# A change to a kernel

A Trainium2 kernel in raw Bass for eight cores. Each change is traced through the code before it is run; then its result is given, and at the end why.

## The inputs

From the reference program:

~~~python
kernel_name = 'mk_seq_preln_d1_jaxref_2048_46e308'
~~~

The reference program's inputs, by name, type and shape, before any split over the cores:

~~~text
L0_attn_x: float32 [4, 4096, 2048]
L0_attn_Wq: float32 [2048, 2048]
L0_attn_Wk: float32 [2048, 2048]
L0_attn_Wv: float32 [2048, 2048]
L0_attn_Wo: float32 [2048, 2048]
L0_attn_norm_w: float32 [2048]
L0_ffn_gate_w: float32 [8, 2048]
L0_ffn_w1: float32 [8, 1024, 2048]
L0_ffn_w2: float32 [8, 2048, 1024]
L0_ffn_w3: float32 [8, 1024, 2048]
L0_ffn_ws1: float32 [1024, 2048]
L0_ffn_ws2: float32 [2048, 1024]
L0_ffn_ws3: float32 [1024, 2048]
~~~

## The kernel

This version passes the check below. Parts that the changes do not touch are left out, as marked.

~~~python
import numpy as np
import concourse.bass as bass
import concourse.mybir as mybir
from concourse.bass_utils import run_bass_kernel_spmd
from concourse.alu_op_type import AluOpType as OP
F32 = mybir.dt.float32
BF16 = mybir.dt.bfloat16
I32 = mybir.dt.int32
U32 = mybir.dt.uint32
AF = mybir.ActivationFunctionType
AX = mybir.AxisListType
D = 2048
H = 16
TOK = 2048
PRE = 384
NG = 80
CAP = 640
NX = 8
SLOTS = NX * CAP
EPS_LN = 1e-5
EPS_RMS = 4e-6
FAR = 65536.0
SMALL = 2.0 ** -32
BACK = 2.0 ** 64
SB0 = 16512
BLOCKS = [(8, 8, [(0, 512), (512, 512)])]
BLOCKS += [(e, CAP // 128, [(0, 256), (256, CAP - 256)]) for e in range(NX)]
BLOCKS += [(8, 8, [(0, 512), (512, 512)])]
NB = len(BLOCKS)
WIDTHS = (256, 304, CAP - 256)
HN = {}
YN = {}
_h = _y = 0
for _b, (_e, _nt, _sp) in enumerate(BLOCKS):
    for _ic in range(8):
        for _s in range(len(_sp)):
            _h += 1
            HN[_b, _ic, _s] = _h
    for _t in range(_nt):
        for _d in range(4):
            _y += 1
            YN[_b, _t, _d] = _y
NRING = 18
NACC = 10
ABUF = [0, 1, 2, 3, 4, 0, 1, 2] + [3, 4, 0, 1, 2, 5] + [3, 4, 0, 1, 2, 5] + [6, 7, 8, 9]
AUSE = [ABUF[:_a].count(ABUF[_a]) for _a in range(24)]
MIXES = ((), (0,), (1, 2), (3,), (4, 5), (6,), (7, 8), (9,))
QH = [(g % 2, g // 2) for g in range(32)] + [(g // 16, g % 16) for g in range(32, NG)]
ON, PO, PH, TC = [], [], [], []
_at = {}
_on = _tc = 0
for _g, (_q, _h) in enumerate(QH):
    PO.append(_at.get("own"))
    PH.append(_at.get(_h))
    TC.append(_tc)
    _tc += 4 if _q else 3
    if _q:
        _on += 1
        _at["own"] = _g
    ON.append(_on)
    _at[_h] = _g
VU = [(0, 0), (1, 0)]
VAT = {}
for _g, (_q, _h) in enumerate(QH):
    _u = None
    if _q == 0 and _h % 2 == 1 and _h < 15:
        _u = (0, _h // 2 + 1)
    elif _q and _h % 2 == 0 and _h < 14:
        _u = (_q, _h // 2 + 1)
    elif 0 < _q < 4 and _h == 14:
        _u = (_q + 1, 0)
    if _u:
# ... lines 73 to 78 stand in the diff
    return TC[g] + n + 1
def own(g):
    return ON[g]
def w_index(g):
    return g // 2 if g < 32 else g - 16
def v_index(q, j):
    return j if q < 2 else (q - 1) * 8 + j
def wo_count(q, tt, dg):
    return (q - 1) * 16 + tt * 4 + dg + 1
def ln_index(q, i):
    return i if q == 0 else 3 + (q - 1) * 4 + i
class Kernel:
    def __init__(self):
        nc = self.nc = bass.Bass("TRN2", target_bir_lowering=False)
        din = lambda n, s: nc.dram_tensor(n, s, F32, kind="ExternalInput").ap()
        self.x_own = din("x_own", [TOK, D])
        self.x_pre = din("x_pre", [PRE, D])
        self.wq_t = din("wq_t", [H, 128, D])
        self.wk_t = din("wk_t", [H, 128, D])
        self.wv_t = din("wv_t", [8, 128, 16 * 256])
        self.wo_t = din("wo_t", [16, 128, D])
        self.nw_t = din("nw_t", [128, 16])
        self.gw_t = din("gw_t", [128, 128])
        self.w1_t = din("w1_t", [9, 8, 128, D])
        self.w3_t = din("w3_t", [9, 8, 128, D])
        self.w2_t = din("w2_t", [9, 8, 128, D])
        self.out = nc.dram_tensor("out", [TOK, D], F32, kind="ExternalOutput").ap()
        dint = lambda n, s, dt: nc.dram_tensor(n, s, dt, kind="Internal").ap()
        self.y1d = dint("y1d", [TOK, D], F32)
        self.x2d = dint("x2d", [16, 128, D], BF16)
        self.xs = dint("xs", [SLOTS, D], BF16)
        self.eo = dint("eo", [SLOTS, D], BF16)
        at = lambda n, s, dt, o: nc.alloc_sbuf_tensor_at(n, s, dt, offset=SB0 + o)
        self.xT = [at("xT%d" % i, [128, 16, 512], BF16, i * 16384) for i in range(2)]
        self.wo = at("wo", [128, 16, D], BF16, 32768)
        self.xp = [at("xp%d" % i, [128, D], BF16, 32768 + 4096 * i) for i in range(7)]
        self.xpT = at("xpT", [128, 16, PRE], BF16, 98304)
        self.vp = [at("vp%d" % i, [128, 3, 256], BF16, 110592 + 1536 * i) for i in range(2)]
        self.y1 = [at("y1_%d" % i, [128, D], F32, 98304 + i * 8192) for i in range(2)]
        self.x2T = at("x2T", [128, D], BF16, 114688)
        self.ob = at("ob", [128, 16, 512], BF16, 118784)
        o = 135168
        self.wk = [at("wk%d" % i, [128, D], BF16, o + 4096 * i) for i in range(2)]
        self.wq = [at("wq%d" % i, [128, D], BF16, o + 8192 + 4096 * i) for i in range(2)]
        self.wv = at("wv", [128, 4096], BF16, o + 16384)
        self.v = [at("v%d" % i, [128, 4, 256], BF16, o + 24576 + 2048 * i) for i in range(2)]
        self.T = at("T", [128, 16, 128], F32, o + 28672)
        self.th = at("th", [128, 512], BF16, o + 36864)
        self.AB = at("AB", [128, 1040], F32, o + 37888)
        self.FW = at("FW", [128, 1040], F32, o + 42048)
        self.kd = at("kd", [128, 512], BF16, o + 46208)
        self.kT = at("kT", [128, 512], BF16, o + 47232)
        self.qt = [at("qt%d" % i, [128, 512], BF16, o + 48256 + 1024 * i) for i in range(2)]
        self.scb = at("scb", [128, 512], BF16, o + 50304)
        self.sq = at("sq", [128, 512], BF16, o + 51328)
        self.Sp = at("Sp", [128, 512], BF16, o + 52352)
        self.Tt = at("Tt", [128, 3, 128], F32, o + 53376)
        self.xb = at("xb", [128, D], BF16, o + 54912)
        self.xn2 = [at("xn2_%d" % i, [128, D], BF16, o + 59008 + 4096 * i) for i in range(3)]
        self.ramp = at("ramp", [128, 128], F32, o + 36864)
        o = 206464
        self.iden = at("iden", [128, 128], BF16, o)
        self.mask = at("mask", [128, 128], BF16, o + 256)
        self.tri = at("tri", [128, 128], BF16, o + 512)
        self.ones = at("ones", [128, 128], BF16, o + 768)
        self.rst = at("rst", [128, 1040], BF16, o + 1024)
        self.nw = at("nw", [128, 16], F32, o + 3104)
# ... lines 146 to 211 left out
        self.d_wo = sem("d_wo")
# ... lines 213 to 320 left out
    def take8(self, t, key, freed):
# ... lines 322 to 324 left out
        elif self.first8[r]:
# ... lines 326 to 330 left out
    def pe_ln(self, t, q, i, src):
        L = ln_index(q, i)
        t.wait_ge(self.v_xn1, L + 1)
        for hf in range(2):
            b = self.take(t, ("ln", L, hf), (self.a_ln, 2 * L + hf + 1))
            for k in range(8):
                ins = t.transpose(self.pbf(b)[:, k * 128:(k + 1) * 128],
                                  src[:, (8 * hf + k) * 128:(8 * hf + k + 1) * 128], self.iden[:, :])
            ins.then_inc(self.t_ln, 1)
# ... lines 340 to 343 left out
    def pe_k(self, t, g):
# ... lines 345 to 347 left out
        t.wait_ge(self.a_ln, 2 * (ln_index(q, 3 if q else 2) + 1))
# ... lines 349 to 364 left out
    def pe_v(self, t, q, j, a):
        n = VN[q, j]
        nt = 4 if q else 3
        t.wait_ge(self.a_ln, 2 * (ln_index(q, nt - 1) + 1))
        b = self.take(t, ("v", n, a), (self.a_v, 2 * n + a + 1))
        for i in range(2 * a, min(2 * a + 2, nt)):
            for k in range(16):
                if a == 0 and i == 0 and k % 8 == 0:
                    t.wait_ge(self.d_wv[k // 8], 16 * (v_index(q, j) + 1))
                ins = t.matmul(self.ps[:, b, (i % 2) * 256:(i % 2 + 1) * 256],
                               self.x_of(q)[:, k, i * 128:(i + 1) * 128],
                               self.wv[:, k * 256:(k + 1) * 256], start=(k == 0), stop=(k == 15))
        ins.then_inc(self.t_v, 1)
    def pe_wo(self, t, q, tt, dg, f0=0, f1=16):
        if f0 == 0:
            t.wait_ge(self.d_wo, 256)
            t.wait_ge(self.a_sq, 16 * (q - 1) + f1)
            self.take(t, ("wo", q, tt, dg), (self.v_y1, wo_count(q, tt, dg)))
        b = self.bank["wo", q, tt, dg]
        for f in range(f0, f1):
            ins = t.matmul(self.ps[:, b, :], self.ob[:, f, tt * 128:(tt + 1) * 128],
                           self.wo[:, f, dg * 512:(dg + 1) * 512], start=(f == 0), stop=(f == 15))
# ... lines 387 to 423 left out
    def pe_left(self, t, q, step, take):
# ... lines 425 to 427 left out
        elif step == 2:
            self.pe_x2(t, n0 + 3, take)
        elif step == 3:
            self.pe_rank(t, n0 + 2, take)
            self.pe_gate(t, n0 + 3, take)
        elif step == 6:
            self.pe_rank(t, n0 + 3, take)
    def pe_ss(self, t, g):
        t.wait_ge(self.a_sq, own(g))
        q, h = QH[g]
        if h == 0 and q > 1:
            t.wait_ge(self.a_rc, q - 1)
        for i in range(4):
            ins = t.matmul(self.ps[:, 7, i:i + 1], self.sq[:, i * 128:(i + 1) * 128], self.ones[:, 0:1],
                           start=(h == 0 and i == 0), stop=(h == 15), skip_group_check=True)
        ins.then_inc(self.t_ss, 1)
    def pe_kt(self, t, g):
        t.wait_ge(self.v_kd, g + 1)
        if g:
            t.wait_ge(self.a_kT, g)
        for i in range(4 if QH[g][0] else 3):
            ins = t.transpose(self.pbf(4)[:, i * 128:(i + 1) * 128],
                              self.kd[:, i * 128:(i + 1) * 128], self.iden[:, :])
        ins.then_inc(self.t_kT, 1)
    def pe_sc(self, t, g):
        t.wait_ge(self.v_qt, own(g))
        if own(g) > 1:
            t.wait_ge(self.v_mask, own(g) - 1)
        for i in range(4):
            c = i * 128
            ins = t.matmul(self.ps[:, 3, c:c + 128], self.kd[:, c:c + 128],
                           self.qt[ON[g] % 2][:, c:c + 128], start=True, stop=True)
        ins.then_inc(self.t_sc, 1)
    def pe_u(self, t, g):
        q, h = QH[g]
        vt = self.v_of(q, h // 2)
        vc = (h % 2) * 128
        t.wait_ge(self.a_kT, g + 1)
        t.wait_ge(self.a_v, 2 * VN[q, h // 2] + 2)
        if g:
            t.wait_ge(self.v_T, TC[g])
        for i in range(4 if q else 3):
            ins = t.matmul(self.ps[:, 5, i * 128:(i + 1) * 128], self.kT[:, i * 128:(i + 1) * 128],
                           vt[:, i, vc:vc + 128], start=True, stop=True)
        ins.then_inc(self.t_u, 1)
    def pe_o(self, t, g):
        q, h = QH[g]
        vt = self.v_of(q, h // 2)
        vc = (h % 2) * 128
        t.wait_ge(self.v_mask, own(g))
        t.wait_ge(self.a_sp, 4 * own(g))
        if own(g) > 1:
            t.wait_ge(self.a_sq, own(g) - 1)
        for i in range(4):
            c = i * 128
            t.matmul(self.ps[:, 6, c:c + 128], vt[:, i, vc:vc + 128], self.scb[:, c:c + 128],
                     start=True, stop=False)
            ins = t.matmul(self.ps[:, 6, c:c + 128], self.Sp[:, c:c + 128],
                           self.qt[ON[g] % 2][:, c:c + 128], start=False, stop=True)
        ins.then_inc(self.t_o, 1)
    def pe_program(self, t):
        t.wait_ge(self.v_cst, 1)
        for i in range(3):
            self.pe_ln(t, 0, i, self.xp[i])
        for a in range(2):
            self.pe_v(t, 0, 0, a)
        for i in range(4):
            self.pe_ln(t, 1, i, self.xp[3 + i])
        self.pe_k(t, 0)
        for a in range(2):
            self.pe_v(t, 1, 0, a)
        for g in range(31):
# ... lines 500 to 511 stand in the diff
                self.pe_q(t, g + 1, 0)
                self.pe_kt(t, g)
                self.pe_q(t, g + 1, 1)
# ... lines 515 to 523 stand in the diff
                self.pe_k(t, g + 1)
            else:
                self.pe_wo(t, 4, 0, 0, 0, 14)
            if g > 31:
                self.pe_o(t, g - 1)
            if g - 1 in VAT and g > 32:
                self.pe_v(t, VAT[g - 1][0], VAT[g - 1][1], 1)
            self.pe_kt(t, g)
            if g == 31:
# ... lines 533 to 540 stand in the diff
            if g == NG - 1:
                self.pe_wo(t, 4, 0, 1, 0, 14)
            self.pe_u(t, g)
            if g + 1 < NG:
                self.pe_q(t, g + 1, 1)
            if g > 31:
                self.pe_ss(t, g - 1)
            if g in VAT:
                self.pe_v(t, VAT[g][0], VAT[g][1], 0)
            if h == 0 and q >= 2:
                self.pe_wo_block(t, q - 1)
        self.pe_wo(t, 4, 0, 2, 0, 7)
        self.pe_o(t, NG - 1)
        self.pe_wo(t, 4, 0, 2, 7, 14)
        self.pe_ss(t, NG - 1)
        self.pe_wo_block(t, 4)
        self.pe_ffn(t)
        t.wait_ge(self.v_flag, 1)
        r = t.value_load(self.flag[0:1, 0:1])
        with t.If(r > CAP):
            self.pe_general(t)
    def pe_xg(self, t, e):
        for j in range(5):
            n = 5 * e + j
            t.wait_ge(self.d_xst[j], 16 * (e + 1))
            for hf in range(2):
                b = self.take8(t, ("xg", n, hf), (self.v_xg if hf else self.a_xg, n + 1))
                for k in range(8):
                    ins = t.transpose(self.pbf(b)[:, k * 128:(k + 1) * 128],
                                      self.xst[j][:, (8 * hf + k) * 128:(8 * hf + k + 1) * 128],
                                      self.iden[:, :])
            ins.then_inc(self.t_xg, 1)
    def pe_ffn(self, t):
        nf = len(self.free)
        self.late = [r % 3 for r in range(nf - 3, nf)]
        self.first8 = [(self.v_mask, 64), (self.a_kT, NG), (self.v_T, t_count(NG - 1, 3)),
                       (self.a_sq, 64), (self.a_rc, 4)] + self.free[nf - 3:]
        self.free8 = []
        for b in range(NB):
            if 0 < b < NB - 1:
                self.count = count[b - 1]
            self.pe_hidden(t, b, BLOCKS[b][2])
            if b == 0:
                t.wait_ge(self.v_flag, 1)
                count = [t.value_load(self.rows[0:1, e:e + 1]) for e in range(NX)]
            if b < NX:
                self.pe_xg(t, b)
            self.pe_down(t, b)
            if 0 < b < NB - 1:
                mark = len(self.free8)
                with t.If(count[b - 1] > 512):
                    self.pe_fifth(t, b, True)
                last = self.free8[mark:]
                del self.free8[mark:]
                with t.Else():
                    self.pe_fifth(t, b, False)
                self.free8[mark:] = last
    def pe_hidden(self, t, b, splits):
        if 0 < b < NB - 1:
            t.wait_ge(self.a_xg, 5 * b)
            t.wait_ge(self.v_xg, 5 * b)
        for ic in range(8):
            for wh in range(2):
                c = 24 * b + 2 * ic + wh
                t.wait_ge(self.d_wr[c % NRING], 16 * (c // NRING + 1))
                for s, (off, w) in enumerate(splits):
                    n = HN[b, ic, s]
# ... lines 608 to 621 left out
                    for k in range(16):
                        if b == 0:
                            rhs = self.s0x[s][:, :, k * 128:(k + 1) * 128]
                        elif b < NB - 1:
# ... lines 626 to 648 left out
    def pe_y(self, t, b, tt, dg):
# ... lines 650 to 652 left out
        elif b < NB - 1:
# ... lines 654 to 707 left out
    def act_rs1(self, a, L):
        a.wait_ge(self.v_ag1, L + 1)
        a.activation(self.mv1[:, 2:3], self.mv1[:, 1:2], AF.Ln, bias=EPS_LN).then_inc(self.a_tmp, 1)
        self.na_tmp += 1
        a.wait_ge(self.a_tmp, self.na_tmp)
        a.activation(self.mv1[:, 3:4], self.mv1[:, 2:3], AF.Exp, scale=-0.5).then_inc(self.a_rs1, 1)
# ... lines 714 to 719 left out
    def act_ln(self, a, q, i):
        L = ln_index(q, i)
        for hf in range(2):
            a.wait_ge(self.t_ln, 2 * L + hf + 1)
            b = self.bank["ln", L, hf]
            a.copy(self.x_of(q)[:, 8 * hf:8 * hf + 8, i * 128:(i + 1) * 128],
                   self.pbf(b).rearrange("p (k t) -> p k t", t=128)).then_inc(self.a_ln, 1)
    def act_v(self, a, q, j, p):
        n = VN[q, j]
        nt = 4 if q else 3
        if p == 0 and q == 0 and j >= 2:
            a.wait_ge(self.t_u, 2 * (2 * j - 3) + 1)
        elif p == 0 and q and v_index(q, j) >= 2:
            a.wait_ge(self.t_o, 2 * v_index(q, j) - 2)
        a.wait_ge(self.t_v, 2 * n + p + 1)
        m = min(2, nt - 2 * p)
        a.copy(self.v_of(q, j)[:, 2 * p:2 * p + m, :],
               self.ps[:, self.bank["v", n, p], 0:256 * m].rearrange("p (i e) -> p i e", e=256)
               ).then_inc(self.a_v, 1)
# ... lines 739 to 788 left out
            a.copy(self.x2T[:, 1024 * hf:1024 * (hf + 1)],
                   self.pbf(self.bank["x2", n, hf])).then_inc(self.a_x2, 1)
    def act_ex(self, a, n):
        a.wait_ge(self.v_mx, n + 1)
        if n:
            a.wait_ge(self.v_idx, n)
        a.activation(self.ex[:, :], self.mx[:, :], AF.Exp, bias=self.rt[:, 0:1],
                     accum_out=self.rt[:, 1:2]).then_inc(self.a_ex, 1)
    def act_kt(self, a, g):
        w = 512 if QH[g][0] else 384
        a.wait_ge(self.t_kT, g + 1)
        if g:
            a.wait_ge(self.t_u, g)
        a.copy(self.kT[:, 0:w], self.pbf(4)[:, 0:w]).then_inc(self.a_kT, 1)
    def act_sp(self, a, g):
        h = QH[g][1]
        a.wait_ge(self.v_Gs, g + 1)
        a.wait_ge(self.v_T, t_count(PH[g], 3 if QH[PH[g]][0] else 2))
        if own(g) > 1:
            a.wait_ge(self.t_o, own(g) - 1)
        for i in range(4):
            if i:
                a.wait_ge(self.v_T, t_count(g, i - 1))
            src = self.Tt[:, i - 1, :] if i else self.T[:, h, :]
            a.mul(self.Sp[:, i * 128:(i + 1) * 128], src, self.Gs[:, g % 2, i:i + 1]).then_inc(self.a_sp, 1)
    def act_thq(self, a, g):
        a.wait_ge(self.t_q, own(g))
        a.wait_ge(self.a_w, g + 1)
        a.activation(self.th[:, :], self.ps[:, self.bank["q", g], :], AF.Tanh,
                     scale=0.5).then_inc(self.a_thq, 1)
    def act_wo_block(self, a, q):
        n0 = 4 * (q - 1)
        self.act_rcol(a, q)
        for tt in range(4):
            if tt >= 1:
                self.act_rs2(a, n0 + tt - 1)
            if tt >= 2:
                self.act_ex(a, n0 + tt - 2)
            if tt >= 1:
                self.act_x2(a, n0 + tt - 1)
        self.act_rs2(a, n0 + 3)
    def act_program(self, a):
        self.na_tmp = 0
        a.wait_ge(self.v_cst, 1)
        self.act_rs0(a, 0)
        self.act_rs0(a, 1)
        self.act_ln(a, 0, 0)
        self.act_rs0(a, 2)
        self.act_ln(a, 0, 1)
        self.act_ln(a, 0, 2)
        self.act_rs0(a, 3)
        self.act_rs0(a, 4)
        for p in range(2):
            self.act_v(a, 0, 0, p)
        self.act_rs0(a, 5)
        self.act_ln(a, 1, 0)
        self.act_rs0(a, 6)
        for i in range(1, 4):
            self.act_ln(a, 1, i)
        self.act_th1(a, 0)
        a.wait_ge(self.v_cst, 2)
        self.act_gates(a, 0)
        for p in range(2):
            self.act_v(a, 1, 0, p)
        a.wait_ge(self.d_cst, 32)
        for g in range(31):
            q, h = QH[g]
# ... lines 856 to 864 stand in the diff
                self.act_kt(a, g)
# ... lines 866 to 874 stand in the diff
            q, h = QH[g]
            if g + 1 < NG:
                self.act_th1(a, g + 1)
            if g - 1 in VAT and g > 32:
                self.act_gates(a, g + 1)
                self.act_ob(a, g - 1)
                self.act_v(a, VAT[g - 1][0], VAT[g - 1][1], 1)
                self.act_kt(a, g)
            else:
                self.act_kt(a, g)
                if g + 1 < NG:
                    self.act_gates(a, g + 1)
                if g > 31:
# ... lines 888 to 904 stand in the diff
        self.act_wo_block(a, 4)
        self.act_ffn(a)
        a.wait_ge(self.v_flag, 1)
        r = a.value_load(self.flag[0:1, 0:1])
        with a.If(r > CAP):
            a.wait_ge(self.f_go, 1)
            for n in range(8 * 4 * NX):
                a.wait_ge(self.f_h, n + 1)
                if n:
                    a.wait_ge(self.f_gd, n)
                a.activation(self.fs[:, :], self.ps[:, 0, :], AF.Silu).then_inc(self.f_sil, 1)
    def act_ffn(self, a):
        for b, (e, nt, splits) in enumerate(BLOCKS):
            for ic in range(8):
                for s, (off, w) in enumerate(splits):
                    n = HN[b, ic, s]
                    a.wait_ge(self.t_h, n)
                    if n > 2:
                        a.wait_ge(self.v_g, n - 2)
                    a.activation(self.sil[n % 2][:, 0:w], self.ps[:, self.bank[0, b, ic, s], 0:w],
                                 AF.Silu).then_inc(self.a_sil, 1)
                if b == 0 and ic == 0:
                    self.act_x2(a, 15)
                if b == 0 and ic < 2:
                    self.act_ex(a, 14 + ic)
            if b < NX:
                for j in range(5):
                    n = 5 * b + j
                    a.wait_ge(self.t_xg, n + 1)
                    a.copy(self.xg[b % 2][:, 0:8, j * 128:(j + 1) * 128],
                           self.pbf(self.bank["xg", n, 0]).rearrange("p (k t) -> p k t", t=128)
                           ).then_inc(self.a_xg, 1)
            if 0 < b < NB - 1:
                for tt in range(nt):
                    m = (b - 1) * 5 + tt
                    if m >= 2:
                        a.wait_ge(self.d_eo[m % 2], 16 * (m // 2))
                    for dg in (0, 2):
                        a.wait_ge(self.t_y, YN[b, tt, dg])
                        a.copy(self.eos[m % 2][:, dg * 512:(dg + 1) * 512],
                               self.ps[:, self.bank["y", b, tt, dg], :]).then_inc(self.a_eo, 1)
    def dve_stats(self, v, L, src):
        for j in range(4):
            ins = v.bn_stats(self.st1[:, 6 * j:6 * j + 6], src[:, 512 * j:512 * (j + 1)])
        ins.then_inc(self.v_tmp, 1)
        self.nv_tmp += 1
        v.wait_ge(self.v_tmp, self.nv_tmp)
        v.bn_aggr(self.mv1[:, 0:2], self.st1[:, :]).then_inc(self.v_ag1, 1)
    def dve_stats1(self, v, L):
        v.wait_ge(self.d_xb, 16 * (L - 6))
        v.wait_ge(self.v_xn1, L)
        self.dve_stats(v, L, self.xb)
    def dve_norm(self, v, L, src):
        v.wait_ge(self.a_rs1, L + 1)
        v.wait_ge(self.v_ag1, L + 1)
        v.tensor_scalar(src[:, :], src[:, :], self.mv1[:, 0:1], self.mv1[:, 3:4],
                        OP.subtract, OP.mult).then_inc(self.v_xn1, 1)
    def dve_gates(self, v, g):
        nt = 4 if QH[g][0] else 3
        v.wait_ge(self.a_w, g + 1)
        f = self.groups(self.AB, 1, nt)
        w = self.groups(self.AB, 261, nt)
        v.tensor_scalar(f, f, 0.5, 0.5, OP.mult, OP.add)
        v.tensor_single_scalar(w, w, 1.0, OP.add).then_inc(self.v_f2, 1)
    def dve_chain(self, v, g):
        q, h = QH[g]
# ... lines 971 to 1115 left out
    def dve_left(self, v, q, step):
# ... lines 1117 to 1119 left out
        elif step in (3, 6):
            self.dve_place(v, n0 + 1 + step // 3)
    def dve_wo_block(self, v, q):
        n0 = 4 * (q - 1)
        v.wait_ge(self.a_rc, q)
        for tt in range(4):
# ... lines 1126 to 1128 left out
            for dg in range(4):
# ... lines 1130 to 1135 left out
                v.scalar_tensor_tensor(y[:, sl], self.ps[:, self.bank["wo", q, tt, dg], :],
# ... lines 1137 to 1161 left out
    def dve_clear(self, v):
        v.memset(self.ones[:, :], 1.0)
        v.memset(self.rst[:, :], 0.0)
        v.memset(self.AB[:, :], 0.0).then_inc(self.v_tmp, 1)
        self.nv_tmp += 1
        v.wait_ge(self.v_tmp, self.nv_tmp)
        v.memset(self.part(self.rst, 0, [[65, 16]]), SMALL)
        v.memset(self.ql[:, 0, :], 0.0)
        v.memset(self.cnt[:, :], 0.0)
        v.memset(self.T[:, :, :], 0.0).then_inc(self.v_cst, 1)
    def dve_stats0(self, v, L):
        v.wait_ge(self.d_xp[L], 16)
        if L:
            v.wait_ge(self.v_ag1, L)
        for j in range(4):
            ins = v.bn_stats(self.st1[:, 6 * j:6 * j + 6], self.xp[L][:, 512 * j:512 * (j + 1)])
        ins.then_inc(self.v_tmp, 1)
        self.nv_tmp += 1
        v.wait_ge(self.v_tmp, self.nv_tmp)
        v.bn_aggr(self.mvp[:, L, 0:2], self.st1[:, :]).then_inc(self.v_ag1, 1)
    def dve_norm0(self, v, L):
        v.wait_ge(self.a_rs1, L + 1)
        v.tensor_scalar(self.xp[L][:, :], self.xp[L][:, :], self.mvp[:, L, 0:1], self.mvp[:, L, 3:4],
                        OP.subtract, OP.mult).then_inc(self.v_xn1, 1)
    def dve_program(self, v):
        self.nv_tmp = 0
        self.dve_consts(v)
        self.dve_clear(v)
        self.dve_stats0(v, 0)
        self.dve_stats0(v, 1)
        self.dve_norm0(v, 0)
        self.dve_stats0(v, 2)
        self.dve_norm0(v, 1)
        self.dve_norm0(v, 2)
        self.dve_stats0(v, 3)
        self.dve_stats0(v, 4)
        self.dve_norm0(v, 3)
        self.dve_stats0(v, 5)
        self.dve_norm0(v, 4)
        self.dve_stats0(v, 6)
        self.dve_norm0(v, 5)
        self.dve_norm0(v, 6)
        v.wait_ge(self.v_cst, 2)
        self.dve_gates(v, 0)
        self.dve_chain(v, 0)
        self.dve_G(v, 0)
        v.memset(self.x2T[:, :], 0.0).then_inc(self.v_cst, 1)
        for g in range(31):
            q, h = QH[g]
            if q:
                if h in (1, 5, 9, 13):
                    self.dve_norm(v, ln_index(2, h // 4), self.xb)
                self.dve_mask(v, g)
                self.dve_gates(v, g + 1)
                self.dve_chain(v, g + 1)
                self.dve_G(v, g + 1)
                if h in (0, 4, 8, 12):
                    self.dve_stats1(v, ln_index(2, h // 4))
            else:
                if g:
                    self.dve_state(v, g - 1)
                self.dve_gates(v, g + 1)
                self.dve_chain(v, g + 1)
                self.dve_q(v, g + 1)
                self.dve_G(v, g + 1)
                self.dve_state(v, g)
# ... lines 1228 to 1235 stand in the diff
                self.dve_lg(v, n0 + 2 + h // 3)
            if g + 1 < NG:
                self.dve_gates(v, g + 1)
            self.dve_mask(v, g)
            self.dve_state(v, g)
            if g + 1 < NG:
# ... lines 1242 to 1249 stand in the diff
                self.dve_wo_block(v, q - 1)
        self.dve_wo_block(v, 4)
        self.dve_ffn(v)
        v.wait_ge(self.v_flag, 1)
        r = v.value_load(self.flag[0:1, 0:1])
        with v.If(r > CAP):
            self.dve_general(v)
    def dve_mix(self, v, T):
        b, u = ABUF[8 + T], AUSE[8 + T]
        y = self.acc[b]
        g1, g2 = self.gg[T % 3]
        v.wait_ge(self.d_acc[b], 16 * (u + 1))
        v.wait_ge(self.d_gg[T % 3], 32 * (T // 3 + 1))
        v.scalar_tensor_tensor(y[:, :], g1[:, :], self.wts[:, T, 0:1], y[:, :], OP.mult,
                               OP.add).then_inc(self.v_tmp, 1)
        self.nv_tmp += 1
        v.wait_ge(self.v_tmp, self.nv_tmp)
        v.scalar_tensor_tensor(y[:, :], g2[:, :], self.wts[:, T, 1:2], y[:, :], OP.mult,
                               OP.add).then_inc(self.v_mix, 1)
    def dve_ffn(self, v):
        for b, (e, nt, splits) in enumerate(BLOCKS):
            for ic in range(8):
                for s, (off, w) in enumerate(splits):
                    n = HN[b, ic, s]
                    v.wait_ge(self.a_sil, n)
                    v.wait_ge(self.t_u3, n)
                    dst = (self.gb[:, ic, off:off + w] if 0 < b < NB - 1
                           else (self.g3 if b else self.g0)[s][:, ic, :])
                    v.tensor_tensor(dst, self.sil[n % 2][:, 0:w], self.ps[:, self.bank[1, b, ic, s], 0:w],
                                    OP.mult).then_inc(self.v_g, 1)
                if b == 0 and ic < 3:
                    if ic:
                        self.dve_rank(v, 13 + ic)
                    if ic < 2:
                        self.dve_lg(v, 14 + ic)
                    for step in LATE[ic]:
                        self.dve_left(v, 4, step)
                if b == NB - 1:
                    for T in MIXES[ic]:
                        self.dve_mix(v, T)
            if b < NX:
                for j in range(5):
                    n = 5 * b + j
                    v.wait_ge(self.t_xg, n + 1)
                    v.tensor_copy(self.xg[b % 2][:, 8:16, j * 128:(j + 1) * 128],
                                  self.pbf(self.bank["xg", n, 1]).rearrange("p (k t) -> p k t", t=128)
                                  ).then_inc(self.v_xg, 1)
            if b == 0:
                for tt in range(nt):
                    y = self.acc[ABUF[tt]]
                    v.wait_ge(self.d_acc[ABUF[tt]], 16 * (AUSE[tt] + 1))
                    for dg in range(4):
                        sl = slice(dg * 512, (dg + 1) * 512)
                        v.wait_ge(self.t_y, YN[b, tt, dg])
                        v.tensor_tensor(y[:, sl], self.ps[:, self.bank["y", b, tt, dg], :], y[:, sl],
                                        OP.add).then_inc(self.v_z, 1)
            elif b < NB - 1:
                for tt in range(nt):
                    m = (b - 1) * 5 + tt
                    if m >= 2:
                        v.wait_ge(self.d_eo[m % 2], 16 * (m // 2))
                    for dg in (1, 3):
                        v.wait_ge(self.t_y, YN[b, tt, dg])
                        v.tensor_copy(self.eos[m % 2][:, dg * 512:(dg + 1) * 512],
                                      self.ps[:, self.bank["y", b, tt, dg], :]).then_inc(self.v_eo, 1)
            else:
                for tt in range(nt):
                    T = 8 + tt
# ... lines 1318 to 1362 left out
    def pool_wv_next(self, p, u):
        if u[0] != 1 and v_index(u[0], u[1]) < 31:
            self.pool_wv(p, v_index(u[0], u[1]) + 1, VN[u])
    def pool_xb(self, p, q, i):
        L = ln_index(q, i)
        if L > 7:
            p.wait_ge(self.t_ln, 2 * L)
        r = ((q - 1) * 4 + i) * 128
        p.dma_start(self.xb[:, :], self.x_own[r:r + 128, :]).then_inc(self.d_xb, 16)
    def pool_scatter(self, p, n):
        p.wait_ge(self.v_idx, n + 1)
        p.wait_ge(self.v_xn2, n + 1)
        if n == 0:
            p.wait_ge(self.d_zero, 16 * (SLOTS // 128))
        for c in range(2):
            p.indirect_dma_start(self.xs[:, :],
                                 bass.IndirectOffsetOnAxis(self.idx[:, n, c:c + 1].bitcast(U32), 0),
                                 self.xn2[n % 3][:, :], None, bounds_check=self.limit,
                                 oob_is_err=False).then_inc(self.d_sc[n % 3], 16)
    def pool_gather(self, p, T):
        if T < 3:
            for i in range(2):
                p.wait_ge(self.d_eo[i], 16 * 20)
            p.wait_ge(self.d_x2, 16 * 16)
            p.wait_ge(self.t_gate, 16)
        else:
            p.wait_ge(self.v_mix, T - 2)
        for c in range(2):
            p.indirect_dma_start(self.gg[T % 3][c][:, :], None, self.eo[:, :],
                                 bass.IndirectOffsetOnAxis(self.idx[:, T, c:c + 1].bitcast(U32), 0),
                                 bounds_check=self.limit, oob_is_err=False).then_inc(self.d_gg[T % 3], 16)
    def pool_chunk(self, p, c):
        b, j = c // 24, c % 24
        e = BLOCKS[b][0]
        if c < NRING:
            if c == 0:
                p.wait_ge(self.t_k, NG - 1)
            elif c == 1:
                p.wait_ge(self.t_k, NG)
            elif c == 2:
                p.wait_ge(self.t_v, 80)
            elif c == 4:
                p.wait_ge(self.t_q, 63)
            elif c == 5:
                p.wait_ge(self.t_q, 64)
            elif c == 6:
                p.wait_ge(self.t_ss, 64)
                p.wait_ge(self.v_T, t_count(NG - 1, 3))
            elif c == 14:
                p.wait_ge(self.t_wo, 64)
        else:
            o, i = (c - NRING) // 24, (c - NRING) % 24
            if i < 16:
                p.wait_ge(self.t_u3, HN[o, i // 2, len(BLOCKS[o][2]) - 1])
            else:
                p.wait_ge(self.t_y, YN[o, BLOCKS[o][1] - 1, 3])
        src = self.w2_t[e, j - 16, :, :] if j >= 16 else (self.w3_t if j % 2 else self.w1_t)[e, j // 2, :, :]
        p.dma_start(self.wr[c % NRING][:, :], src).then_inc(self.d_wr[c % NRING], 16)
    def pool_program(self, p):
        self.limit = p.to_reg(SLOTS - 1)
        p.iota(self.xrow[:, :], [[-1, 128]], channel_multiplier=1,
               allow_small_or_imprecise_dtypes=True).then_inc(self.p_iota, 1)
        p.iota(self.iota8[:, :], [[1, 8]], channel_multiplier=0,
               allow_small_or_imprecise_dtypes=True).then_inc(self.p_iota, 1)
        for i in range(3):
            p.dma_start(self.xp[i][:, :], self.x_pre[i * 128:(i + 1) * 128, :]).then_inc(self.d_xp[i], 16)
        self.pool_wv(p, 0, 0)
        for i in range(4):
            p.dma_start(self.xp[3 + i][:, :], self.x_own[i * 128:(i + 1) * 128, :]).then_inc(self.d_xp[3 + i], 16)
        self.pool_wk(p, 0)
        self.pool_wq(p, 0)
        self.pool_wk(p, 1)
        p.dma_start(self.nw[:, :], self.nw_t[:, :]).then_inc(self.d_cst, 16)
        p.dma_start(self.gw[:, :], self.gw_t[:, :]).then_inc(self.d_cst, 16)
        self.pool_wv(p, 1, 1)
# ... lines 1438 to 1458 stand in the diff
                    self.pool_scatter(p, n0)
                    self.pool_scatter(p, n0 + 1)
                elif h in (4, 7):
                    self.pool_scatter(p, n0 + 1 + h // 3)
        for c in range(14):
            self.pool_chunk(p, c)
        self.pool_scatter(p, 12)
        self.pool_scatter(p, 13)
        for c in range(14, 24 * NB):
            if c == 24 * NB - 6:
                for T in range(3):
                    self.pool_gather(p, T)
            if c == 24 * NB - 2:
                self.pool_gather(p, 3)
            if c == 22:
                self.pool_scatter(p, 14)
            if c == 24:
                self.pool_scatter(p, 15)
            self.pool_chunk(p, c)
        for T in range(4, 16):
            self.pool_gather(p, T)
        p.wait_ge(self.v_flag, 1)
        r = p.value_load(self.flag[0:1, 0:1])
        with p.If(r > CAP):
            p.wait_ge(self.f_go, 1)
            n = 0
            for e in range(NX):
                for blk in range(4):
                    u = 4 * e + blk
                    if u:
                        p.wait_ge(self.f_y, 4 * u)
                    for ic in range(8):
                        p.dma_start(self.f2[ic][:, :], self.w2_t[e, ic, :, :]).then_inc(self.f_w2, 16)
                    for ic in range(8):
                        if n:
                            p.wait_ge(self.f_h, n)
                        p.dma_start(self.f13[0][:, :], self.w1_t[e, ic, :, :]).then_inc(self.f_w13, 16)
                        p.dma_start(self.f13[1][:, :], self.w3_t[e, ic, :, :]).then_inc(self.f_w13, 16)
                        n += 1
    def sp_x(self, s, n):
        if n >= 2:
            s.wait_ge(self.d_y1[n % 2], 16 * (n // 2))
            s.wait_ge(self.v_xn2, n - 1)
        s.dma_start(self.y1[n % 2][:, :], self.x_own[n * 128:(n + 1) * 128, :]).then_inc(self.d_xr[n % 2], 16)
    def sp_y1(self, s, n):
        s.wait_ge(self.v_y1, 4 * (n + 1))
        s.dma_start(self.y1d[n * 128:(n + 1) * 128, :], self.y1[n % 2][:, :]).then_inc(self.d_y1[n % 2], 16)
    def sp_x2(self, s, n):
        s.wait_ge(self.a_x2, 2 * (n + 1))
        s.dma_start(self.x2d[n, :, :], self.x2T[:, :]).then_inc(self.d_x2, 16)
    def sp_acc(self, s, a):
        T = a if a < 8 else a - 8
        b, u = ABUF[a], AUSE[a]
        if u:
            s.wait_ge(self.d_out[b], 16 * u)
        elif b < 2:
            s.wait_ge(self.d_y1[b], 16 * 8)
            s.wait_ge(self.v_xn2, 15 + b)
        elif b == 2:
            for i in range(3):
                s.wait_ge(self.d_sc[i], 32 * len(range(i, 16, 3)))
        elif b < 5:
            s.wait_ge(self.t_wo, 64)
        elif b == 5:
            for i in range(2):
                s.wait_ge(self.d_eo[i], 16 * 20)
# ... lines 1525 to 1529 left out
    def sp_out(self, s, a):
        T = a if a < 8 else a - 8
# ... lines 1532 to 1557 left out
    def sp_program(self, s):
# ... lines 1559 to 1639 left out
        with s.If(r > CAP):
# ... lines 1641 to 1643 left out
            for e in range(NX):
                for blk in range(4):
# ... lines 1646 to 1650 left out
                    for tt in range(4):
                        T = 4 * blk + tt
# ... lines 1653 to 1671 left out
def _tile_weights(inp):
# ... lines 1673 to 1682 left out
    return dict(
# ... lines 1684 to 1686 left out
        wo_t=np.ascontiguousarray(Wo.T.reshape(16, 128, D)),
# ... lines 1688 to 1716 left out
~~~

## The check

Each version is built for the chip and then run in the instruction-level simulator with its race detector on. The run must end, and the outputs must be finite and agree with the reference within bounds. A version can fail by a data race, a semaphore race, a deadlock, NaN or inf, wrong values, a read of memory that it has not written, or a refusal by the build. The simulator fills memory that was never written with NaN and refuses most reads of bytes that still belong to an earlier tile.

## Change 1, to the kernel above

~~~diff
--- before.py
+++ after.py
@@ -73,6 +73,7 @@
         VAT[_g] = _u
         VU.append(_u)
 VN = {u: i for i, u in enumerate(VU)}
+ROWS_AT = (1, 5, 9, 13)
 LEFT = (1, 2, 3, 4, 6)
 LATE = ((1, 2), (3, 4), (6,))
 def t_count(g, n):
@@ -500,12 +501,18 @@
             q, h = QH[g]
             self.pe_k(t, g + 1)
             if q:
+                if g in VAT:
+                    self.pe_v(t, VAT[g][0], VAT[g][1], 0)
+                elif g - 1 in VAT:
+                    self.pe_v(t, VAT[g - 1][0], VAT[g - 1][1], 1)
                 self.pe_kt(t, g)
                 if g > 1:
                     self.pe_ss(t, g - 2)
                 self.pe_sc(t, g)
                 if h in (2, 6, 10, 14):
                     self.pe_ln(t, 2, h // 4, self.xb)
+                if g in VAT:
+                    self.pe_v(t, VAT[g][0], VAT[g][1], 1)
             else:
                 if g:
                     self.pe_u(t, g - 1)
@@ -515,9 +522,8 @@
                 if g:
                     self.pe_o(t, g - 1)
                 self.pe_u(t, g)
-            if g in VAT:
-                for a in range(2):
-                    self.pe_v(t, VAT[g][0], VAT[g][1], a)
+                if g in VAT:
+                    self.pe_v(t, VAT[g][0], VAT[g][1], 0)
         for g in range(31, NG):
             q, h = QH[g]
             if g + 1 < NG:
@@ -533,8 +539,8 @@
                 self.pe_ss(t, 29)
             if q >= 2 and h in LEFT:
                 self.pe_left(t, q - 1, h, self.take)
-            if h in (4, 7, 10, 13) and 1 < q < 4:
-                self.pe_ln(t, q + 1, (h - 4) // 3, self.xb)
+            if h in ROWS_AT and 1 < q < 4:
+                self.pe_ln(t, q + 1, h // 4, self.xb)
             if g + 1 < NG:
                 self.pe_q(t, g + 1, 0)
             self.pe_sc(t, g)
@@ -856,9 +862,15 @@
             self.act_th1(a, g + 1)
             self.act_gates(a, g + 1)
             if q:
+                if g in VAT:
+                    self.act_v(a, VAT[g][0], VAT[g][1], 0)
+                elif g - 1 in VAT:
+                    self.act_v(a, VAT[g - 1][0], VAT[g - 1][1], 1)
                 self.act_kt(a, g)
                 if h in (2, 6, 10, 14):
                     self.act_ln(a, 2, h // 4)
+                if g in VAT:
+                    self.act_v(a, VAT[g][0], VAT[g][1], 1)
             else:
                 if g:
                     self.act_sp(a, g - 1)
@@ -866,9 +878,8 @@
                 self.act_thq(a, g + 1)
                 if g:
                     self.act_ob(a, g - 1)
-            if g in VAT:
-                for p in range(2):
-                    self.act_v(a, VAT[g][0], VAT[g][1], p)
+                if g in VAT:
+                    self.act_v(a, VAT[g][0], VAT[g][1], 0)
             if not q and h in (1, 5, 9, 13):
                 self.act_rs1(a, ln_index(2, h // 4))
         for g in range(31, NG):
@@ -888,17 +899,17 @@
                     self.act_ob(a, g - 1)
             if q >= 2 and h == 2:
                 self.act_x2(a, 4 * (q - 2) + 3)
-            if h in (4, 7, 10, 13) and 1 < q < 4:
-                self.act_ln(a, q + 1, (h - 4) // 3)
+            if q >= 2 and h in (2, 5):
+                self.act_ex(a, 4 * (q - 2) + 2 + h // 5)
+            if h in ROWS_AT and 1 < q < 4:
+                self.act_ln(a, q + 1, h // 4)
             self.act_sp(a, g)
             if g + 1 < NG:
                 self.act_thq(a, g + 1)
             if g in VAT:
                 self.act_v(a, VAT[g][0], VAT[g][1], 0)
-            if h in (3, 6, 9, 12) and 1 < q < 4:
-                self.act_rs1(a, ln_index(q + 1, h // 3 - 1))
-            if q >= 2 and h in (1, 4):
-                self.act_ex(a, 4 * (q - 2) + 2 + h // 4)
+            if h + 1 in ROWS_AT and 1 < q < 4:
+                self.act_rs1(a, ln_index(q + 1, h // 4))
             if h == 0 and q >= 2:
                 self.act_wo_block(a, q - 1)
         self.act_ob(a, NG - 1)
@@ -1228,8 +1239,8 @@
         for g in range(31, NG):
             q, h = QH[g]
             n0 = 4 * (q - 2)
-            if h in (4, 7, 10, 13) and 1 < q < 4:
-                self.dve_norm(v, ln_index(q + 1, (h - 4) // 3), self.xb)
+            if h in ROWS_AT and 1 < q < 4:
+                self.dve_norm(v, ln_index(q + 1, h // 4), self.xb)
             if q >= 2 and h in (3, 6):
                 self.dve_rank(v, n0 + 1 + h // 3)
             if q >= 2 and h in (1, 3):
@@ -1242,8 +1253,8 @@
                 self.dve_chain(v, g + 1)
                 self.dve_q(v, g + 1)
                 self.dve_G(v, g + 1)
-            if h in (2, 5, 8, 11) and 1 < q < 4:
-                self.dve_stats1(v, ln_index(q + 1, h // 3))
+            if h in (0, 3, 7, 11) and 1 < q < 4:
+                self.dve_stats1(v, ln_index(q + 1, (h + 1) // 4))
             if q >= 2:
                 self.dve_left(v, q - 1, h)
             if h == 0 and q >= 2:
@@ -1438,21 +1449,25 @@
         self.pool_wq(p, 1)
         self.pool_xb(p, 2, 0)
         for g, (q, h) in enumerate(QH):
+            if (q, h) == (1, 15):
+                p.dma_start(self.wo[:, h, :], self.wo_t[h, :, :]).then_inc(self.d_wo, 16)
             if g > 32 and g - 1 in VAT:
                 self.pool_wv_next(p, VAT[g - 1])
             if g + 1 < NG and QH[g + 1][0] and w_index(g + 1) + 2 < 64:
                 self.pool_wk(p, w_index(g + 1) + 2)
                 self.pool_wq(p, w_index(g + 1) + 2)
-            if q == 1:
+            if q == 1 and h < 15:
                 if h == 0:
                     p.wait_ge(self.t_ln, 14)
                 p.dma_start(self.wo[:, h, :], self.wo_t[h, :, :]).then_inc(self.d_wo, 16)
-            if g < 32 and g in VAT:
-                self.pool_wv_next(p, VAT[g])
-            if q == 1 and h in (2, 6, 10, 14):
-                self.pool_xb(p, 2 + h // 14, (h // 4 + 1) % 4)
-            if 1 < q < 4 and h in (4, 7, 10, 13) and (q, h) != (3, 13):
-                self.pool_xb(p, q + 1 + h // 13, ((h - 1) // 3) % 4)
+            if 0 < g < 32 and g - 1 in VAT:
+                self.pool_wv_next(p, VAT[g - 1])
+            if q == 1 and h in (2, 6, 10):
+                self.pool_xb(p, 2, h // 4 + 1)
+            if (q, h) == (1, 15):
+                self.pool_xb(p, 3, 0)
+            if 1 < q < 4 and h in ROWS_AT and (q, h) != (3, 13):
+                self.pool_xb(p, q + 1 + h // 13, (h // 4 + 1) % 4)
             if q >= 2:
                 n0 = 4 * (q - 2)
                 if h == 0:
~~~

### Trace

1. Hunks in order.
 - Constants: adds `ROWS_AT = (1, 5, 9, 13)`.
 - PE, loop `range(31)`: the two halves of `pe_v` are split. On odd g, half 0 of `VAT[g]` (or half 1 of `VAT[g-1]`) now stands before `pe_kt`, and half 1 of `VAT[g]` after `pe_ln`. On even g only half 0 stays at the end. Touches the ring banks from `take`, `t_v`, `a_ln`, `d_wv`.
 - PE, loop `range(31, NG)`: `pe_ln(q+1, ..)` moves from h 4,7,10,13 to 1,5,9,13.
 - ACT, first loop: `act_v` gets the same split (`a_v`, buffers `v`, `vp`).
 - ACT, second loop: `act_ex` moves from h 1,4 to 2,5; `act_ln` goes to ROWS_AT; `act_rs1` goes to h 0,4,8,12.
 - DVE: norm at ROWS_AT, `dve_stats1` at h 0,3,7,11 (`xb`, `mv1`, `st1`).
 - Pool: `wo[:, 15]` moves ahead of the weight loads at g=31, `pool_wv_next` comes one trip later for g<32, and the `pool_xb` slots change.

2. Which g of the first loop are in VAT? There q = g % 2 and h = g // 2.
 - q = 0, h odd below 15 gives g = 2, 6, ..., 26 with units (0,1)..(0,7).
 - q = 1, h even below 14 gives g = 1, 5, ..., 25 with units (1,1)..(1,7).
 - `0 < _q < 4 and _h == 14` gives g = 29 with unit (2,0).
 In this loop VAT therefore also holds one unit of the next token group, q = 2.

3. Is the order of `t_v` kept? PE at g=1 does (1,1) halves 0 and 1, at g=2 (0,1) half 0, at g=3 (0,1) half 1, at g=5 (1,2) both. That is VN order, and ACT follows the same list, so `2 * n + a + 1` matches. Unit (0,1) is first read by `pe_u(4)`, at g=4, after its half 1 at g=3.

4. Buffer reuse in `act_v`, middle trip g=5, unit (1,2): it waits `t_o` >= 2·2−2 = 2. That count comes from `pe_o(3)`, run in PE trip 4, ahead of trip 5. Unit (0,2) at g=6 waits `t_u` >= 3, which `pe_u(2)` gives in trip 2. Both waits can be met.

5. Inputs of the moved `pe_v`. Its first wait is `t.wait_ge(self.a_ln, 2 * (ln_index(q, nt - 1) + 1))`.
 - For q = 0: 2·(2+1) = 6. For q = 1: `ln_index(1, 3)` = 3+0+3 = 6, so 14. Both are met by the `pe_ln` calls before the loop, as `act_program` performs all seven `act_ln` there (two increments each).
 - For unit (2,0): `ln_index(2, 3)` = 3+4+3 = 10, so the wait is for 22.

6. Where does `a_ln` reach 22? `act_ln` increments twice per L after `t.wait_ge`-style waits on `t_ln`: `a.wait_ge(self.t_ln, 2 * L + hf + 1)`. The rows of q = 2 are transposed by `if h in (2, 6, 10, 14): self.pe_ln(t, 2, h // 4, self.xb)`, at g = 5, 13, 21 and 29 for i = 0, 1, 2, 3. Before trip 29 the first three have run, so `a_ln` tops out at 14 + 6 = 20. The last two increments need `pe_ln(2, 3)` in trip 29 itself.

7. PE trip g = 29 in the changed text, in program order: `pe_k(30)`; then, since q = 1 and 29 is in VAT, `self.pe_v(t, VAT[g][0], VAT[g][1], 0)`, that is `pe_v(2, 0, 0)`; then `pe_kt(29)`, `pe_ss(27)`, `pe_sc(29)`; only then `pe_ln(2, 3)`. PE waits for `a_ln` >= 22 with the count at 20, while the `pe_ln` that leads to 21 and 22 stands behind that wait in the same stream.

8. Can something else raise `a_ln`? The only printed increments are in `act_ln`. ACT in trip 29 performs `act_v(2, 0, 0)` ahead of `act_kt` and `act_ln(2, 3)`; it waits `t_v` >= 2n+1 for that unit, which PE never posts. Even if ACT skipped ahead, `act_ln(2,3)` needs `t_ln` 21 and 22, which only `pe_ln(2,3)` gives. The engines' streams are in program order, and the Trainium skill page on PSUM says a waiting engine gets no help from reordering: only an LDWEIGHTS is pulled ahead in TensorE's queue, matmuls stay in order. The transposes are matmuls, so they remain behind the wait. In the old text `pe_v` for VAT[29] stood after the whole `if q` block, hence after `pe_ln(2, 3)`; the move removed that order.

9. Remaining places, briefly.
 - `xb` loads: (2,1..3) at h 2,6,10 and (3,0) at g=31, fifth load, so `d_xb` >= 80 for L = 11 in DVE trip 32 can be met. Then h 1,5,9,13 load i = 1,2,3 and (q+2, 0). `pool_xb` waits `t_ln` >= 2L each time.
 - Stats h 0,3,7,11, `act_rs1` h 0,4,8,12, norm h 1,5,9,13: each stage precedes the next. Stats at h=0 to norm at h=1 now spans `dve_wo_block`; whether that block touches `mv1` or `st1` lies in left-out lines.
 - `act_ex(n0+2)` at h=2 comes after `dve_lg` at h=1, ahead of `dve_rank` at h=3; `act_ex(n0+3)` at h=5 after the place of step 3 and ahead of rank at h=6.
 - `pool_wv_next` at g−1 for g<32 covers every key once: trip 27 handles VAT[26], trip 30 handles VAT[29]. All sixteen `wo` rows are still issued, 256 in all.

10. Weighing: the fault of steps 5 to 8 is certain on every schedule, since one engine waits on a count that depends on its own later instruction. Nothing found earlier races or reads wrong bytes. The forecast is a deadlock in PE trip 29, with PE held at `a_ln` >= 22 and ACT held at `t_v`, the other engines stopping behind them.

Verdict before the run: it deadlocks (chance of passing: 2 in 100).

### Result

The version deadlocked.

~~~text
DeadlockException: Deadlock detected!
simulate(): machine quiescent with 5 timeline(s) still parked — deadlock:
  Core 0: PE waits for ACT, ACT waits for PE.
  The program has branches, so an instruction said to be still to come may never run.
  Core 0: PE is stuck at I-2871 (EventSemaphore, just before kernel.py:375): a_ln (Sem184) is 20 and must be >= 22. ACT I-37673 (TensorCopy, kernel.py:731) would add 1, but comes 6 instructions after I-37667, where ACT is stuck; 17 more instructions would add to it.
  Core 0: ACT is stuck at I-37667 (EventSemaphore, just before kernel.py:742): t_v (Sem187) is 32 and must be >= 33. PE I-2906 (Matmult, kernel.py:375) would add 1, but comes 35 instructions after I-2871, where PE is stuck; 47 more instructions would add to it.
  Core 0: PL is stuck at I-47728 (EventSemaphore, just before kernel.py:1363): t_k (Sem185) is 31 and must be >= 32. PE I-2995 (Matmult, kernel.py:352) would add 1, but comes 124 instructions after I-2871, where PE is stuck; 48 more instructions would add to it.
  Core 0: DVE is stuck at I-42057 (EventSemaphore, just before kernel.py:1017): t_sc (Sem189) is 14 and must be >= 15. PE I-2923 (Matmult, kernel.py:459) would add 1, but comes 52 instructions after I-2871, where PE is stuck; 49 more instructions would add to it.
  Core 0: SP is stuck at I-49706 (EventSemaphore, just before kernel.py:1517): t_u (Sem190) is 29 and must be >= 31. PE I-3002 (Matmult, kernel.py:471) would add 1, but comes 131 instructions after I-2871, where PE is stuck; 50 more instructions would add to it.
~~~

## Trying a fix

Step 7 found this fault. PE, stuck before line 375 with `a_ln` at 20 of 22, is in `pe_v(2, 0, 0)` at g = 29. ACT, at `t_v` 32 of 33, holds the matching early `act_v`. Both need half 0 after `pe_ln(2, 3)` and `act_ln(2, 3)`; other units can stay early.

~~~diff
--- before.py
+++ after.py
@@ -502,5 +502,5 @@
             self.pe_k(t, g + 1)
             if q:
-                if g in VAT:
+                if g in VAT and VAT[g][0] == q:
                     self.pe_v(t, VAT[g][0], VAT[g][1], 0)
                 elif g - 1 in VAT:
@@ -513,4 +513,6 @@
                     self.pe_ln(t, 2, h // 4, self.xb)
                 if g in VAT:
+                    if VAT[g][0] != q:
+                        self.pe_v(t, VAT[g][0], VAT[g][1], 0)
                     self.pe_v(t, VAT[g][0], VAT[g][1], 1)
             else:
@@ -863,5 +865,5 @@
             self.act_gates(a, g + 1)
             if q:
-                if g in VAT:
+                if g in VAT and VAT[g][0] == q:
                     self.act_v(a, VAT[g][0], VAT[g][1], 0)
                 elif g - 1 in VAT:
@@ -871,4 +873,6 @@
                     self.act_ln(a, 2, h // 4)
                 if g in VAT:
+                    if VAT[g][0] != q:
+                        self.act_v(a, VAT[g][0], VAT[g][1], 0)
                     self.act_v(a, VAT[g][0], VAT[g][1], 1)
             else:
~~~

At g = 29 the patched streams run both halves of unit (2, 0) behind the last transposes of q = 2, so `a_ln` reaches 22 first. PE and ACT keep the same order and the totals of `t_v` and `a_v` do not change. The risk lies after this point, where the moved `xb` stages and `act_ex` calls have not yet been run; their printed waits are in a workable order, though some left-out lines matter. A pass is likely. Chance of passing: 84 in 100.

The patched version passed the check.

The patched version passes, which confirms the order at g = 29; it was not run on a chip. The patch cures the fault. It gives up the early half 0 of unit (2, 0) alone: both its halves again follow the last row tile, while the split of the other units stays. Neither engine's half of the patch was run alone. The forecast leaned on left-out lines for the moved `xb` stages, and the check found no fault there.

## Why change 1 failed

The deciding rule comes from the code: each of two streams waited on a count that the other engine raises only after a later instruction of the waiting stream. In the original kernel `pe_v` and `act_v` stood after the whole `if q` block, hence after the last row tile of the new token group.

By the code both engines need the mend: either side's early wait alone would still close the cycle (not run). A chip would hang too; the Trainium skill's page on hangs lists unsatisfiable semaphore waits as a cause.

The trace in hindsight. The forecast before the first run was right, and steps 5 to 7 decided it.

Step 8 is wrong in one attribution: "the Trainium skill page on PSUM says a waiting engine gets no help from reordering". What that page states is that an LDWEIGHTS may overlap in-flight matmuls and that matmuls start and complete in program order. That the wait for `a_ln` also holds the later transposes follows from the order of PE's stream in the code, and the message bears it out.

Step 9 leaves `dve_wo_block` open because of left-out lines. The deadlocked run stopped before g = 31, but the patched version keeps those moves and passed.

To carry over. When work that waits on a semaphore is moved earlier in a stream, evaluate its wait for every trip of the loop, the trips with an exceptional unit included. Check that no increment the wait needs depends, directly or through another engine's waits, on an instruction that now stands behind it in the same stream.
